# A change to a kernel

A Trainium2 kernel in raw Bass. Each change is traced through the code before it is run; then its result is given, and at the end why.

## The inputs

From the reference program:

~~~python
kernel_name = 'mk_xattn_ffn_d1_seqx_r4_43d380'
~~~

The reference program's inputs, by name, type and shape:

~~~text
x: float32 [4, 512, 512]
ctx_512: float32 [4, 512, 128]
L0_xattn_W_k: float32 [128, 128]
L0_xattn_b_k: float32 [128]
L0_xattn_ln_gamma: float32 [512]
L0_xattn_ln_beta: float32 [512]
L0_ffn_Wg: float32 [8, 512, 512]
L0_ffn_Wu: float32 [8, 512, 512]
L0_ffn_Wd: float32 [8, 512, 512]
L0_ffn_Ga: float32 [2, 512, 64]
L0_ffn_Gb: float32 [2, 64, 512]
L0_ffn_Ua: float32 [2, 512, 64]
L0_ffn_Ub: float32 [2, 64, 512]
L0_ffn_Da: float32 [2, 512, 64]
L0_ffn_Db: float32 [2, 64, 512]
L0_ffn_Wr: float32 [512, 8]
L0_ffn_temperature: float32 [1]
~~~

## The kernel

This version passes the check below. Parts that the changes do not touch are left out, as marked.

~~~python
import math
from contextlib import ExitStack
import concourse.bass as bass
from concourse import mybir
B, S, D = 4, 512, 512
C = 128
E, F, R = 8, 512, 64
P = 128
KT = D // P
FT = F // P
TT = S // P
NBLK = B
LORA_EXPERTS = 2
POSITIONS = E
PLAIN = E - LORA_EXPERTS
PAIRS = ((0, 1), (2, 3))
FIRST_HALF = -1
EARLIER = FT
UNIT_CREDIT = 2
BLOCK_CREDIT = 4
GOLDEN_CENTER = 1.0 / math.e
GOLDEN_LOWER = 0.5 - math.log(4.0 / 3.0)
Z_LOWER = math.log(GOLDEN_LOWER / (1.0 - GOLDEN_LOWER))
Z_UPPER = 2.0 ** -23
SCALE = 512.0 ** -0.5
LN_EPS = 1e-5
SIM_EPS = 1e-6
EPS_OF_VAR = SIM_EPS / SCALE ** 2
ROUTER_STEPS = 14
OUT_BANK = [0, 1]
SIM_BANK = [2, 3, 0, 1]
STEPS = 2 * (POSITIONS - 1)
SWAP = POSITIONS - 1
GATE, UP = 0, 1
BANK_B, BANK_C = 1, 2
COMBO = {1: 2, 2: 3, 3: 7, 4: 1, 5: 4, 6: 5, 7: 6}
C12, C11, C22, C21 = 0, 1, 2, 3
DOWN_ORDER = (0, 2, 1, 3)
LORA_JOBS = ((0, 2), (0, 0), (0, 1), (1, 2), (1, 0), (1, 1))
HALF = S // 2
FIRST, SECOND, WHOLE = slice(0, HALF), slice(HALF, S), slice(0, S)
def xattn_ffn_kernel(nc, x, xT, ctxT, wkT, bk, gamma, beta, wg, wu, wd, loraT, lora, wr, temperature, out):
    fp32 = mybir.dt.float32
    f32r = mybir.dt.float32r
    ALU = mybir.AluOpType
    ACT = mybir.ActivationFunctionType
    AX = mybir.AxisListType
    with ExitStack() as ctx:
        def sb(name, shape, dt=fp32):
            return ctx.enter_context(nc.sbuf_tensor(name, shape, dt))
        def sem(name):
            return ctx.enter_context(nc.semaphore(name))
        arena_at = nc.sbuf_base + (-nc.sbuf_base) % 32
        arena = sb("arena", [P, (32 + 64 + 72 + 16 + 16) * 256])
        KB = 1024
        def at(name, kb, shape, dt=fp32):
            return nc.alloc_sbuf_tensor_at(name, shape, dt, offset=arena_at + int(kb * KB))
# ... lines 58 to 83 left out
        wd_lo = at("wd_lo", 160, [P, FT, D], f32r)
        wd_hi = at("wd_hi", 136, [P, FT, D], f32r)
        mids = [at(f"mids{h}", kb, [P, FT, S]) for h, kb in enumerate((176, 152))]
        mids_lo = [at(f"mids_lo{h}", kb, [P, FT, S], f32r) for h, kb in enumerate((176, 152))]
        mids_hi = [at(f"mids_hi{h}", kb, [P, FT, S], f32r) for h, kb in enumerate((168, 144))]
# ... lines 89 to 94 left out
        x_spill = nc.dram_tensor("x_spill", [2, 2, P, KT * S], fp32, kind="Internal").ap()
        x21_spill = nc.dram_tensor("x21_spill", [P, 2 * S], fp32, kind="Internal").ap()
        acc_spill = nc.dram_tensor("acc_spill", [P, 2 * TT * D], fp32, kind="Internal").ap()
        merged = nc.dram_tensor("merged", [LORA_EXPERTS, 3, 512, 512], fp32, kind="Internal").ap()
# ... lines 99 to 128 left out
        rw = sb("rw", [P, B * TT * E])
        def in_raw(first, n):
            return w_raw[:, :, :, :].rearrange("p m k c -> p (m k c)")[:, first * 512:(first + n) * 512]
# ... lines 132 to 139 left out
        def xn(a, t):
            return xn_first[:, t, :] if a == 0 else x_cols[:, t, :]
# ... lines 142 to 144 left out
        tiles = ctx.enter_context(nc.psum_tensor("tiles", [P, 4, 512], fp32))
        gate_up = ctx.enter_context(nc.psum_tensor("gate_up", [P, 4, 512], fp32))
# ... lines 147 to 211 left out
        stored = sem("stored")
# ... lines 213 to 237 left out
        mids_lo_made = sem("mids_lo_made")
        d_mm = sem("d_mm")
        d_added = sem("d_added")
        merged_stored = sem("merged_stored")
        def reach(eng, s, count):
            if not isinstance(count, int) or count > 0:
                eng.wait_ge(s, count)
        def tile_of(a, t):
            return xacc[:, bass.ds((a * TT + t) * D, D)]
        def plain(ap):
            return ap.bitcast(fp32)
        def logitsT_of(a):
            return logitsT_last if a == B - 1 else logitsT_early
        def first_raw(m):
            return first_raw_all[:, (1 + m) * KT * S:(2 + m) * KT * S].rearrange("p (k i) -> p k i", k=KT)
        def block_of(xT, a):
            return xT[:, a * KT * S:(a + 1) * KT * S].rearrange("p (k i) -> p k i", k=KT)
        def expert_of(k):
            s = 1 + k % SWAP
            return s + LORA_EXPERTS if s < PLAIN else s - PLAIN
        def weights_of(k, m):
            e = expert_of(k)
            return merged[e, m, :, :] if e < LORA_EXPERTS else (wg, wu, wd)[m][e, :, :]
        def x_operand(i, kt):
            cols = slice(kt * S, (kt + 1) * S)
            if i in (4, 5, 6):
                return tx_hi[:, i - 4, cols], tx_lo[:, i - 4, cols]
            first = {1: 0, 2: 2, 7: KT, 3: KT + 2}[i] + kt
            cols = slice(first * S, (first + 1) * S)
            return xT_hi[:, cols], xT_lo[:, cols]
        def mids_before(j):
            k, q = j // 4, j % 4
            if q == 3:
                return 8 * k + C11 + 1
            return 8 * k - 4 + C11 + 1
        def gate_bank(j):
            return gate_up[:, 3 * (j % 2), :]
        def rows_of(bank):
            return bank.rearrange("p (h c) -> p h c", h=2)
        block = ctx.enter_context(nc.Block())
        @block.sync
        def _(sp):
            def load_x(a):
                sp.dma_start(xacc[:, a * TT * D:(a + 1) * TT * D].rearrange("p (t c) -> p t c", t=TT),
                             x[a, :, :].rearrange("(t p) c -> p t c", p=P)).then_inc(x_loaded, 16)
            def load_piece(j):
                k, m, f = j // 4, j % 4 // 2, j % 2
                source = weights_of(k, m).rearrange("(k p) f -> p k f", p=P)
                for g, cols in ((0, f + 2), (1, f)):
                    sp.dma_start(piece[j % 3][:, 2 * g:2 * g + 2, :].rearrange("p g (k c) -> p (g k) c", k=2),
                                 source[:, :, cols * P:(cols + 1) * P]).then_inc(piece_loaded[j % 3], 16)
            def load_next_piece(j):
                if j < 4 * STEPS:
                    sp.wait_ge(p_mm[4], j - 2)
                    load_piece(j)
            def load_wd(k):
                sp.dma_start(wd_raw[:, :, :], weights_of(k, 2).rearrange("(k p) f -> p k f", p=P)).then_inc(wd_loaded, 16)
            def load_lora_base(job):
                e, m = LORA_JOBS[job]
                sp.dma_start(lora_w[:, :, :], (wg, wu, wd)[m][e, :, :].rearrange("(k p) f -> p k f", p=P)).then_inc(lora_loaded, 16)
            def load_lora_factors(job):
                e, m = LORA_JOBS[job]
                for rows in (slice(0, R), slice(R, 2 * R)):
                    sp.dma_start(lora_a[rows, :], loraT[m, e, :, :]).then_inc(lora_loaded, 16)
                    sp.dma_start(lora_b[rows, :], lora[m, e, :, :]).then_inc(lora_loaded, 16)
            def store_acc(a):
                half = slice((a - 2) * TT * D, (a - 1) * TT * D)
                sp.wait_ge(acc_done, BLOCK_CREDIT + (a + 1) * TT)
                sp.dma_start(acc_spill[:, half], xacc[:, a * TT * D:(a + 1) * TT * D]).then_inc(acc_stored[a - 2], 16)
            def store_merged(job):
                e, m = LORA_JOBS[job]
                sp.wait_ge(lora_added, 2 * job + 2)
                sp.dma_start(merged[e, m, :, :].rearrange("(k p) f -> p k f", p=P), lora_w[:, :, :]).then_inc(merged_stored, 16)
            def store_out(i, count):
                sp.wait_ge(d_added, count)
                sp.dma_start(out[i // TT, (i % TT) * P:(i % TT + 1) * P, :], xacc[:, i * D:(i + 1) * D])\
                  .then_inc(stored, 16)
            def load_xT(a):
                sp.dma_start(x_cols, xT[a, :, :].rearrange("(k p) i -> p k i", p=P)).then_inc(xT_loaded, 16)
            def load_context(a):
                sp.dma_start(ctxT_sb, ctxT[a, :, :]).then_inc(ctx_loaded, 16)
            def load_xT0(h):
                cols = slice(h * HALF, (h + 1) * HALF)
                sp.dma_start(x_cols[:, :, cols], xT[0, :, cols].rearrange("(k p) i -> p k i", p=P)).then_inc(xT0_loaded[h], 16)
            def load_x0(ts):
                for t in ts:
                    sp.dma_start(xacc[:, t * D:(t + 1) * D], x[0, t * P:(t + 1) * P, :]).then_inc(x0_loaded[t], 16)
# ... lines 325 to 349 left out
            def store_x(a):
                sp.wait_ge(xT_lo_ready, (a + 1) * TT)
                for part, xT_part in enumerate((xT_hi, xT_lo)):
                    sp.dma_start(x_spill[a - 2, part, :, :], plain(xT_part[:, a * KT * S:(a + 1) * KT * S])).then_inc(x_stored, 16)
            def quadrant(b, part, first):
                return x_spill[b, part, :, first * S:(first + 2) * S]
            def load_back(slot, source):
                sp.dma_start(x_back[:, slot, :], source).then_inc(x_back_loaded, 16)
# ... lines 358 to 377 left out
            for k in range(1, STEPS):
# ... lines 379 to 394 left out
                    sp.dma_start(x21_spill, x_back[:, 2, :]).then_inc(x21_stored, 16)
                    sp.wait_ge(sums_made, 7)
                    sp.wait_ge(x21_stored, 16)
                    load_back(3, quadrant(1, 0, 2))
                    load_back(2, quadrant(1, 1, 2))
                if k != SWAP:
                    load_next_piece(4 * k + 4)
                sp.wait_ge(d_mm, 8 * k)
                load_wd(k)
                if k == SWAP:
                    for i in range(2 * TT):
                        store_out(i, 8 * (k - 1) + i + 1)
                    sp.wait_ge(x_ready, 8)
                    sp.dma_start(xacc[:, 2 * TT * D:], acc_spill).then_inc(acc_loaded, 16)
                    load_next_piece(4 * k + 4)
                if k == SWAP - 1:
                    sp.wait_ge(sums_made, 8)
                    load_back(2, x21_spill)
                load_next_piece(4 * k + 5)
                if k < len(LORA_JOBS):
                    store_merged(k)
            for i in range(2 * TT):
                store_out(2 * TT + i, 8 * (STEPS - 1) + i + 1)
            sp.wait_ge(stored, 16 * B * TT)
        @block.gpsimd
        def _(pool):
            nc.gpsimd.memset(ident[:, :], 0.0).then_inc(consts_made, 1)
            nc.gpsimd.memset(below[:, :, :], 1.0).then_inc(consts_made, 1)
            nc.gpsimd.memset(neg_half[:, :], -0.5).then_inc(consts_made, 1)
            nc.gpsimd.memset(fold[:, :], 0.0).then_inc(consts_made, 1)
            nc.gpsimd.memset(zt[:, 0, :], 0.0).then_inc(zeros_made, 1)
            pool.wait_ge(consts_made, 4)
            nc.gpsimd.affine_select(out=ident[:, :], in_=ident[:, :], compare_op=ALU.not_equal, fill=1.0,
                                    base=0, pattern=[[-1, P]], channel_multiplier=1).then_inc(masks_made, 1)
            nc.gpsimd.affine_select(out=below[:, :, :], in_=below[:, :, :], compare_op=ALU.is_gt, fill=0.0,
                                    base=0, pattern=[[1, E], [-1, E]], channel_multiplier=0).then_inc(masks_made, 1)
            for i in range(2):
                nc.gpsimd.affine_select(out=fold[:, :], in_=fold[:, :], compare_op=ALU.not_equal, fill=1.0,
                                        base=-i * E, pattern=[[-1, E]], channel_multiplier=1).then_inc(masks_made, 1)
                pool.wait_ge(masks_made, i + 3)
            pool.sem_inc(lo_made, UNIT_CREDIT)
            def inverse_root(a, i):
                pool.wait_ge(var_ready[i], a + 2)
                nc.gpsimd.tensor_tensor(rstd[:, i, :], var[:, i, :], neg_half[:, :], ALU.pow)\
                  .then_inc(rstd_ready[i], 1)
            def half_inverse_root(h, i):
                cols = slice(2 * h, 2 * h + 2)
                pool.wait_ge(var_ready[i], h + 1)
                nc.gpsimd.tensor_tensor(rstd[:, i, cols], var[:, i, cols], neg_half[:, cols], ALU.pow)\
                  .then_inc(rstd_ready[i], 1)
            def mean_shift(made, cols=slice(0, TT)):
                pool.wait_ge(rstd_ready[2], made)
                pool.wait_ge(neg_mean_made, made)
                nc.gpsimd.tensor_tensor(shift[:, cols], neg_mean[:, cols], rstd[:, 2, cols], ALU.mult).then_inc(shift_ready, 1)
            def low_part(n, f, tokens=WHOLE):
                pool.wait_ge(hi_made, n * FT + f + 1 + EARLIER)
                if tokens == WHOLE:
                    pool.wait_ge(down_mm, n * TT + BLOCK_CREDIT)
                nc.gpsimd.tensor_tensor(mid_lo[:, f, tokens], mid[:, f % 2, tokens], plain(mid_hi[:, f, tokens]),
                                        ALU.subtract).then_inc(lo_made, 1)
            def first_gate_up_low_parts(pieces):
                for f in pieces:
                    cols = slice(f * P, (f + 1) * P)
                    pool.wait_ge(w_hi_made, f + 1)
                    for m in range(2):
                        ins = nc.gpsimd.tensor_tensor(w_lo[:, m, :, cols], first_raw(m)[:, :, cols],
                                                      plain(w_hi[:, m, :, cols]), ALU.subtract)
                    ins.then_inc(w_gu_ready, 1)
            def first_down_low_part(k):
                pool.wait_ge(w_hi_made, 5)
                ins = nc.gpsimd.tensor_tensor(w_lo[:, 2, k, :], first_raw(2)[:, k, :], plain(w_hi[:, 2, k, :]), ALU.subtract)
                if k == FT - 1:
                    ins.then_inc(w_d_ready, 1)
            def load_again(b, first, product):
                pool.wait_ge(p_mm[product], 4 * SWAP)
                cols = slice((b * KT + first) * S, (b * KT + first + 2) * S)
                for part, xT_part in enumerate((xT_hi, xT_lo)):
                    pool.dma_start(xT_part[:, cols], x_spill[b, part, :, first * S:(first + 2) * S].bitcast(f32r)).then_inc(x_again[product], 16)
# ... lines 473 to 482 left out
            for f in range(FT):
                first_down_low_part(f)
            def first_expert(n, tokens=WHOLE):
                low_part(n, 0, tokens)
                inverse_root(n + 1, 1)
                low_part(n, 1, tokens)
                low_part(n, 2, tokens)
                inverse_root(n + 1, 2)
                mean_shift(n + 3)
                low_part(n, 3, tokens)
# ... lines 493 to 502 left out
        def _(act):
# ... lines 504 to 508 left out
            def split_gate_up(g, f, src):
                cols = slice(f * P, (f + 1) * P)
                for m in range(2):
                    ins = nc.scalar.activation(w_hi[:, m, :, cols], src(m)[:, :, cols], ACT.Copy)
                ins.then_inc(w_hi_made, 1)
            def split_down(src):
                nc.scalar.activation(w_hi[:, 2, :, :], src(2), ACT.Copy).then_inc(w_hi_made, 1)
            def raw(m):
                return w_raw[:, m, :, :]
            def unit(n, f, tokens=WHOLE):
                u = n * FT + f + EARLIER
                act.wait_ge(gu_mm, u + 1)
                act.wait_ge(mid_made, u - 1 + UNIT_CREDIT)
                nc.scalar.activation(silu[:, f % 2, tokens], gate_up[:, 2 * (f % 2), tokens], ACT.Silu)\
                  .then_inc(silu_made, 1)
                act.wait_ge(mid_made, u + 1 + UNIT_CREDIT)
                if tokens == WHOLE:
                    act.wait_ge(down_mm, n * TT + BLOCK_CREDIT)
                nc.scalar.activation(mid_hi[:, f, tokens], mid[:, f % 2, tokens], ACT.Copy).then_inc(hi_made, 1)
            def center_context(a):
                act.wait_ge(ctx_sum_made, a + 1)
                reach(act, kv_mm, 2 * a)
                nc.scalar.activation(ctx_centered, ctxT_sb, ACT.Identity, scale=float(S), bias=neg_ctx_sum[:, 0:1])\
                  .then_inc(ctx_centered_made, 1)
            def copy_kv(a):
                act.wait_ge(kv_mm, 2 * a + 1)
                act.wait_ge(out_mm, 2 * a)
                nc.scalar.activation(kv, gate_up[:, 2, :].rearrange("p (j d) -> p j d", j=4), ACT.Copy, scale=1.0 / S)\
                  .then_inc(kv_ready, 1)
            def copy_kvT(a):
                act.wait_ge(kv_mm, 2 * a + 2)
                reach(act, sim_mm, a * TT)
                nc.scalar.activation(kvT, gate_up[:, 3, :], ACT.Identity, bias=bk_col[:, 0:1]).then_inc(kvT_ready, 1)
            def copy_outT(a, banks, hs=range(2)):
                for h in hs:
                    act.wait_ge(out_mm, 2 * a + h + 1)
                    nc.scalar.activation(outT[:, h * HALF:(h + 1) * HALF], banks[:, OUT_BANK[h], 0:HALF], ACT.Copy)\
                      .then_inc(outT_ready, 1)
            def router_functions(a):
                act.wait_ge(logits_read, a + 1)
                nc.scalar.activation(tanh_z[:, :, :], z[:, :, :], ACT.Tanh, scale=0.5).then_inc(router_act, 1)
                act.wait_ge(router_act, 4 * a + 1)
                nc.scalar.activation(dist[:, :, :], tanh_z[:, :, :], ACT.Abs, scale=0.5, bias=half_less_center[:, 0:1])\
                  .then_inc(router_act, 1)
                act.wait_ge(router_act, 4 * a + 2)
                nc.scalar.activation(w_zone[:, :, :], dist[:, :, :], ACT.Exp, scale=-1.0 / 0.1).then_inc(router_act, 1)
                nc.scalar.activation(fb[:, :, :], dist[:, :, :], ACT.Exp, scale=-1.0 / 0.3).then_inc(router_act, 1)
            def exps(a, pair):
                for t in pair:
                    act.wait_ge(max_ready, a * TT + t + 1)
                    nc.scalar.activation(zt[:, t, :], zt[:, t, :], ACT.Exp, bias=negmax[:, t:t + 1],
                                         accum_out=esum[:, t:t + 1]).then_inc(exp_done, 1)
            def normalise(a, t, out_after, made):
                act.wait_ge(shift_ready, made)
                if t == 0 and a > 0:
                    if out_after:
                        act.wait_ge(out_mm, 2 * a + 4)
                    else:
                        act.wait_ge(transposed, a * TT)
                nc.scalar.activation(xn(a, t), tile_of(a, t), ACT.Identity, scale=rstd[:, 2, t:t + 1], bias=shift[:, t:t + 1])\
                  .then_inc(xn_ready, 1)
            def x_high_part(a, t, bank):
                act.wait_ge(transposed, a * TT + t + 1)
                nc.scalar.activation(block_of(xT_hi, a)[:, :, t * P:(t + 1) * P],
                                     bank.rearrange("p (k i) -> p k i", k=KT), ACT.Copy).then_inc(xT_hi_ready, 1)
            def lora_high_parts(q):
                act.wait_ge(lora_loaded, 80 * q + 80)
                nc.scalar.activation(lora_a_split[:, :], lora_a[:, :], ACT.Copy).then_inc(lora_hi, 1)
                nc.scalar.activation(lora_b_hi[:, :], lora_b[:, :], ACT.Copy).then_inc(lora_hi, 1)
# ... lines 578 to 607 left out
            act.wait_ge(center_made, 1)
            def first_expert(n, more, tokens=WHOLE):
                if more:
                    center_context(n + 2)
# ... lines 612 to 636 left out
            def t_high_part(to, source, made):
                act.wait_ge(t_made, made)
                nc.scalar.activation(to, source, ACT.Copy).then_inc(t_hi_made, 1)
# ... lines 640 to 643 left out
            def piece_high_part(j):
                if j < 4 * STEPS:
                    act.wait_ge(piece_summed[j % 3], 4 * (j // 3) + 4)
                    nc.scalar.activation(piece_hi[j % 3][:, :, :], piece[j % 3][:, 1:8, :], ACT.Copy)\
                       .then_inc(piece_hi_made, 1)
            def wd_high_part(k):
                act.wait_ge(wd_loaded, 16 * k + 16)
                nc.scalar.activation(wd_hi[:, :, :], wd_raw[:, :, :], ACT.Copy).then_inc(wd_hi_made, 1)
            def copy_p1(j):
                act.wait_ge(p_mm[1], j + 1)
                if j % 4 in (1, 2):
                    act.wait_ge(gates_made, 8 * (j // 4) + 4 * (j % 4 - 1) + C11 + 1)
                else:
                    reach(act, mids_made, mids_before(j))
                nc.scalar.activation(gate_up[:, BANK_C, :], gate_bank(j), ACT.Copy).then_inc(s1_made, 1)
            def copy_p5(j):
                act.wait_ge(p_mm[5], j + 1)
                reach(act, c_made[C22], j)
                nc.scalar.activation(p5_sb[:, :], gate_up[:, BANK_B, :], ACT.Copy).then_inc(p5_made, 1)
            def copy_u2(j):
                act.wait_ge(p_mm[6], j + 1)
                reach(act, c_made[C12], j)
                nc.scalar.activation(u2_sb, rows_of(gate_bank(j)), ACT.Copy).then_inc(u2_made, 1)
            def gate_silu(k, m, c):
                j = 4 * k + m
                if c == C21:
                    act.wait_ge(p_mm[4], j + 1)
                    nc.scalar.activation(gates[m][:, c, :], gate_bank(j), ACT.Silu).then_inc(gates_made, 1)
                elif c == C11:
                    act.wait_ge(p_mm[2], j + 1)
                    nc.scalar.activation(gates[m][:, c, :], gate_up[:, BANK_C, :], ACT.Silu).then_inc(gates_made, 1)
                else:
                    act.wait_ge(c_made[c], j + 1)
                    nc.scalar.activation(gates[m][:, c, :], gates[m][:, c, :], ACT.Silu).then_inc(gates_made, 1)
            def mid_high_part(k, m, c):
                act.wait_ge(mids_made, 8 * k + 4 * m + c + 1)
                h, f = 1 if c in (C12, C22) else 0, m if c in (C12, C11) else m + 2
                nc.scalar.activation(mids_hi[h][:, f, :], mids[h][:, f, :], ACT.Copy).then_inc(mids_hi_made, 1)
# ... lines 682 to 778 left out
        def _(dve):
            dve.sem_inc(mid_made, UNIT_CREDIT)
            dve.sem_inc(acc_done, BLOCK_CREDIT)
            def set_eps(i, half, eps):
                nc.vector.memset(var[:, i, 2 * half:2 * half + 2], eps).then_inc(eps_set[i], 1)
            def spread(i, mv, a, scale, eps, plus=None):
                dve.wait_ge(bn_done[i], (a + 1) * TT)
                set_eps(i, 1, eps)
                for t in range(TT):
                    nc.vector.bn_aggr(mv[:, t, :], bn[:, t, :]).then_inc(mv_done[i], 1)
                dve.wait_ge(eps_set[i], 2 * a + 2)
                dve.wait_ge(mv_done[i], (a + 1) * TT)
                if i == 2:
                    nc.vector.tensor_scalar(neg_mean[:, :], mv[:, :, 0], -1.0, None, ALU.mult).then_inc(neg_mean_made, 1)
                nc.vector.scalar_tensor_tensor(var[:, i, :], mv[:, :, 1], scale, var[:, i if plus is None else plus, :],
                                               ALU.mult, ALU.add).then_inc(var_ready[i], 1)
            def x_low_part(a, t, bank):
                dve.wait_ge(xT_hi_ready, a * TT + t + 1)
                cols = slice(t * P, (t + 1) * P)
                nc.vector.tensor_tensor(block_of(xT_lo, a)[:, :, cols], bank.rearrange("p (k i) -> p k i", k=KT),
                                        plain(block_of(xT_hi, a)[:, :, cols]), ALU.subtract).then_inc(xT_lo_ready, 1)
            def half_stats(h, i, mv, scale, eps, source, plus=None):
                pair = slice(2 * h, 2 * h + 2)
                for t in PAIRS[h]:
                    if i == 0:
                        dve.wait_ge(x0_loaded[t], 16)
                    else:
                        dve.wait_ge(sim_mm if i == 1 else x2_ready, t + 1)
                    nc.vector.bn_stats(bn[:, t, :], source(t)).then_inc(bn_done[i], 1)
                dve.wait_ge(bn_done[i], 2 * h + 2)
# ... lines 809 to 815 left out
                if i == 2:
                    nc.vector.tensor_scalar(neg_mean[:, pair], mv[:, pair, 0], -1.0, None, ALU.mult).then_inc(neg_mean_made, 1)
                nc.vector.scalar_tensor_tensor(var[:, i, pair], mv[:, pair, 1], scale, var[:, i if plus is None else plus, pair],
                                               ALU.mult, ALU.add).then_inc(var_ready[i], 1)
            def context_sum(a):
                dve.wait_ge(ctx_loaded, 16 * a + 16)
                reach(dve, ctx_centered_made, a)
                nc.vector.tensor_reduce(neg_ctx_sum[:, :], ctxT_sb, AX.X, ALU.add, negate=True).then_inc(ctx_sum_made, 1)
            def x_stats(a):
                dve.wait_ge(x_loaded, 16 * a)
                set_eps(0, 0, EPS_OF_VAR * LN_EPS)
                for t in range(TT):
                    nc.vector.bn_stats(bn[:, t, :], tile_of(a, t)).then_inc(bn_done[0], 1)
                spread(0, mv1, a, EPS_OF_VAR, EPS_OF_VAR * LN_EPS)
            def sim_scores(a, logits_of=None):
                for t in range(TT):
                    dve.wait_ge(sim_mm, a * TT + t + 1)
                    if t == 0:
                        dve.wait_ge(var_ready[0], a + 2)
                        set_eps(1, 0, 0.0)
                    if t == 1 and logits_of is not None:
                        read_logits(logits_of, gate_up)
                    nc.vector.bn_stats(bn[:, t, :], tiles[:, SIM_BANK[t], :]).then_inc(bn_done[1], 1)
                spread(1, mv2, a, 1.0, 0.0, plus=0)
                read_scores(range(TT))
            def read_scores(ts):
                for t in ts:
                    nc.vector.scalar_tensor_tensor(zt[:, t, :], tiles[:, SIM_BANK[t], :], mv2[:, t, 0:1], gamma_sb[:, :],
                                                   ALU.subtract, ALU.mult).then_inc(sim_read, 1)
            def sim_norm(a, pair, rstd_count=None):
                dve.wait_ge(rstd_ready[1], a + 2 if rstd_count is None else rstd_count)
                for t in pair:
                    dve.wait_ge(sim_read, a * TT + t + 1)
                    nc.vector.scalar_tensor_tensor(zt[:, t, :], zt[:, t, :], rstd[:, 1, t:t + 1], beta_sb[:, :],
                                                   ALU.mult, ALU.add).then_inc(z_ready, 1)
            def row_maxima(a, pair):
                for t in pair:
                    dve.wait_ge(z_ready, a * TT + t + 1)
                    nc.vector.tensor_reduce(negmax[:, t:t + 1], zt[:, t, :], AX.X, ALU.max, negate=True)\
                      .then_inc(max_ready, 1)
            def add_attention(a, ts=range(TT)):
                for t in ts:
                    dve.wait_ge(exp_done, a * TT + t + 1)
                    nc.vector.reciprocal(rsum[:, t:t + 1], esum[:, t:t + 1]).then_inc(rsum_ready, 1)
                    dve.wait_ge(rsum_ready, a * TT + t + 1)
                    nc.vector.scalar_tensor_tensor(tile_of(a, t), zt[:, t, :], rsum[:, t:t + 1], tile_of(a, t),
                                                   ALU.mult, ALU.add).then_inc(x2_ready, 1)
            def ln2_stats(a):
                dve.wait_ge(x2_ready, a * TT + TT)
                set_eps(2, 0, LN_EPS)
                for t in range(TT):
                    nc.vector.bn_stats(bn[:, t, :], tile_of(a, t)).then_inc(bn_done[2], 1)
                spread(2, mv3, a, 1.0, LN_EPS)
            def read_logitsT(a, banks):
                dve.wait_ge(logitsT_mm, a + 1)
                nc.vector.tensor_scalar(logitsT_of(a), banks[0:2 * E, 2, :], inv_temp[0:2 * E, 0:1], None, ALU.mult)\
                  .then_inc(logitsT_read, 1)
            def read_logits(a, banks):
                dve.wait_ge(logits_mm, a + 1)
                nc.vector.tensor_scalar(z[:, :, :], banks[:, 3, 0:TT * E].rearrange("p (t e) -> p t e", t=TT),
                                        1.0, None, ALU.mult).then_inc(logits_read, 1)
            def router(a):
                count = [0]
                def step(ins):
                    ins.then_inc(router_dve, 1)
                    count[0] += 1
                    dve.wait_ge(router_dve, a * ROUTER_STEPS + count[0])
                def over_experts(v):
                    return v[:, :, None].broadcast_to([P, TT, E])
# ... lines 885 to 911 left out
                ins.then_inc(rw_ready, 1)
            def unit(n, f, tokens=WHOLE):
                u = n * FT + f + EARLIER
                dve.wait_ge(silu_made, u + 1)
                dve.wait_ge(lo_made, u - 1 + UNIT_CREDIT)
                nc.vector.tensor_tensor(mid[:, f % 2, tokens], silu[:, f % 2, tokens], gate_up[:, 2 * (f % 2) + 1, tokens],
                                        ALU.mult).then_inc(mid_made, 1)
            def accumulate(n, b, s):
                for t in range(TT):
                    dve.wait_ge(down_mm, n * TT + t + 1 + BLOCK_CREDIT)
                    nc.vector.scalar_tensor_tensor(tile_of(b, t), tiles[:, t, :],
                                                   rw[:, bass.ds((b * TT + t) * E + s, 1)], tile_of(b, t),
                                                   ALU.mult, ALU.add).then_inc(acc_done, 1)
            def split_gate_up(g, f, src):
                cols = slice(f * P, (f + 1) * P)
                dve.wait_ge(w_hi_made, g * 5 + f + 1)
                for m in range(2):
                    ins = nc.vector.tensor_tensor(w_lo[:, m, :, cols], src(m)[:, :, cols], plain(w_hi[:, m, :, cols]),
                                                  ALU.subtract)
                ins.then_inc(w_gu_ready, 1)
            def split_down(g, src):
                dve.wait_ge(w_hi_made, g * 5 + 5)
                nc.vector.tensor_tensor(w_lo[:, 2, :, :], src(2), plain(w_hi[:, 2, :, :]), ALU.subtract)\
                  .then_inc(w_d_ready, 1)
            def raw(m):
                return w_raw[:, m, :, :]
            def lora_a_low_part(job):
                dve.wait_ge(lora_hi, 2 * job + 2)
                nc.vector.tensor_tensor(lora_a_split[R:2 * R, :], lora_a[R:2 * R, :], plain(lora_a_split[R:2 * R, :]),
                                        ALU.subtract).then_inc(lora_a_split_done, 1)
            def add_lora(job):
                dve.wait_ge(lora_mm, job + 1)
                for h in range(2):
                    part = lora_w[:, 2 * h:2 * h + 2, :]
                    nc.vector.tensor_tensor(part, part, tiles[:, 2 * h:2 * h + 2, :], ALU.add).then_inc(lora_added, 1)
            def piece_sums(j):
                if j >= 4 * STEPS:
                    return
                w = piece[j % 3]
                a21, a22, a11, a12, s1, s2, s3, s4 = (w[:, i, :] for i in range(8))
                dve.wait_ge(piece_loaded[j % 3], 32 * (j // 3 + 1))
                nc.vector.tensor_tensor(s1, a21, a22, ALU.add).then_inc(piece_summed[j % 3], 1)
                nc.vector.tensor_tensor(s3, a11, a21, ALU.subtract).then_inc(piece_summed[j % 3], 1)
                dve.wait_ge(piece_summed[j % 3], 4 * (j // 3) + 1)
                nc.vector.tensor_tensor(s2, s1, a11, ALU.subtract).then_inc(piece_summed[j % 3], 1)
                dve.wait_ge(piece_summed[j % 3], 4 * (j // 3) + 3)
                nc.vector.tensor_tensor(s4, a12, s2, ALU.subtract).then_inc(piece_summed[j % 3], 1)
            def piece_low_part(j):
                if j >= 4 * STEPS:
                    return
                dve.wait_ge(piece_hi_made, j + 1)
                for first, last in ((1, 5), (5, 8)):
                    ins = nc.vector.tensor_tensor(piece_lo[j % 3][:, first:last, :], piece[j % 3][:, first:last, :],
                                                  plain(piece_hi[j % 3][:, first - 1:last - 1, :]), ALU.subtract)
                ins.then_inc(piece_ready[j % 3], 1)
            def wd_low_part(k):
                dve.wait_ge(wd_hi_made, k + 1)
                for h in range(2):
                    part = slice(2 * h, 2 * h + 2)
                    ins = nc.vector.tensor_tensor(wd_lo[:, part, :], wd_raw[:, part, :], plain(wd_hi[:, part, :]),
                                                  ALU.subtract)
                ins.then_inc(wd_ready, 1)
            def c_target(k, which, m, c):
                if which == GATE:
                    return gates[m][:, c, :]
                h, f = 1 if c in (C12, C22) else 0, m if c in (C12, C11) else m + 2
                return mids[h][:, f, :]
            def combine(k, which, m, c):
                j = 4 * k + 2 * which + m
                target = c_target(k, which, m, c)
                if c == C12:
                    dve.wait_ge(u2_made, j + 1)
                    dve.wait_ge(p_mm[3], j + 1)
                    ins = nc.vector.tensor_tensor(rows_of(target), u2_sb, rows_of(gate_up[:, BANK_B, :]), ALU.add)
                else:
                    dve.wait_ge(p5_made, j + 1)
                    dve.wait_ge(p_mm[7], j + 1)
                    ins = nc.vector.tensor_tensor(target, p5_sb[:, :], gate_bank(j), ALU.add)
                ins.then_inc(c_made[c], 1)
            def make_mid(k, m, c):
                j = 4 * k + 2 + m
                target = c_target(k, UP, m, c)
                dve.wait_ge(gates_made, 8 * k + 4 * m + c + 1)
                if c == C21:
                    dve.wait_ge(p_mm[4], j + 1)
                    nc.vector.tensor_tensor(target, gates[m][:, c, :], gate_bank(j), ALU.mult).then_inc(mids_made, 1)
                elif c == C11:
                    dve.wait_ge(p_mm[2], j + 1)
                    ins = nc.vector.tensor_tensor(target, gates[m][:, c, :], gate_up[:, BANK_C, :], ALU.mult)
                    ins.then_inc(mids_made, 1)
                else:
                    dve.wait_ge(c_made[c], j + 1)
                    nc.vector.tensor_tensor(target, gates[m][:, c, :], target, ALU.mult).then_inc(mids_made, 1)
            def add_down(k, h):
                b, s = 2 * (k // SWAP) + h, 1 + k % SWAP
                for t in range(TT):
                    dve.wait_ge(d_mm, 8 * k + 4 * h + t + 1)
                    nc.vector.scalar_tensor_tensor(tile_of(b, t), tiles[:, t, :],
                                                   rw[:, (b * TT + t) * E + s:(b * TT + t) * E + s + 1], tile_of(b, t),
                                                   ALU.mult, ALU.add).then_inc(d_added, 1)
            def difference(to, left, right):
                nc.vector.tensor_tensor(to, left, right, ALU.subtract).then_inc(t_made, 1)
            def t_low_part(made, to, source, hi):
                dve.wait_ge(t_hi_made, made)
                nc.vector.tensor_tensor(to, source, plain(hi), ALU.subtract).then_inc(x_ready, 1)
            t3 = slice(KT * S, KT * S + 2 * S)
            def x_sum(to, a, first):
                cols = slice((a * KT + first) * S, (a * KT + first + 2) * S)
                nc.vector.tensor_tensor(tx_sum[:, to, :], plain(xT_hi[:, cols]), plain(xT_lo[:, cols]), ALU.add)\
                  .then_inc(sums_made, 1)
            def back_sum(to, other, loaded):
                dve.wait_ge(x_back_loaded, 16 * loaded)
                nc.vector.tensor_tensor(x_back[:, to, :], x_back[:, to, :], x_back[:, other, :], ALU.add).then_inc(sums_made, 1)
            def mid_low_part(k, m, c):
                dve.wait_ge(mids_hi_made, 8 * k + 4 * m + c + 1)
                h, f = 1 if c in (C12, C22) else 0, m if c in (C12, C11) else m + 2
                nc.vector.tensor_tensor(mids_lo[h][:, f, :], mids[h][:, f, :], plain(mids_hi[h][:, f, :]), ALU.subtract)\
                  .then_inc(mids_lo_made, 1)
            def lora_b_low_part(job):
                nc.vector.tensor_tensor(lora_b_lo[:, :], lora_b[:, :], plain(lora_b_hi[:, :]), ALU.subtract)\
                  .then_inc(lora_b_split_done, 1)
# ... lines 1033 to 1039 left out
            def scores_of(t):
                return tiles[:, SIM_BANK[t], :]
            def x_of(t):
                return tile_of(0, t)
# ... lines 1044 to 1071 left out
            dve.wait_ge(inv_temp_made, 1)
            def first_expert(n, more, tokens=WHOLE):
                a = n + 1
                if more:
# ... lines 1076 to 1226 left out
                mid_low_part(k, 0, C11)
                piece_low_part(j + 4)
                mid_low_part(k, 0, C22)
                if k != 0:
                    wd_low_part(k)
                if lora:
                    add_lora(k)
                make_mid(k, 0, C21)
                combine(k, UP, 1, C12)
                mid_low_part(k, 0, C21)
                make_mid(k, 1, C12)
            k = STEPS - 1
            combine(k, UP, 1, C22)
            make_mid(k, 1, C11)
            mid_low_part(k, 1, C12)
            make_mid(k, 1, C22)
            mid_low_part(k, 1, C11)
            mid_low_part(k, 1, C22)
            make_mid(k, 1, C21)
            mid_low_part(k, 1, C21)
            add_down(k, 0)
            add_down(k, 1)
        @block.tensor
        def _(pe):
            pe.sem_inc(down_mm, BLOCK_CREDIT)
            def three_passes(dst, w_h, w_l, x_h, x_l, first, last):
                nc.tensor.matmul(dst, w_h, x_h, start=first, stop=False)
                nc.tensor.matmul(dst, w_h, x_l, start=False, stop=False)
                return nc.tensor.matmul(dst, w_l, x_h, start=False, stop=last)
            def project_kv(a):
                pe.wait_ge(ctx_centered_made, a + 1)
                for j in range(4):
                    ins = nc.tensor.matmul(gate_up[:, 2, j * C:(j + 1) * C], ctx_centered[:, j * P:(j + 1) * P], wkT_sb,
                                           start=True, stop=True)
                ins.then_inc(kv_mm, 1)
            def project_kvT(a):
                nc.tensor.matmul(gate_up[:, 3, :], wkT_sb, ctxT_sb, start=True, stop=True).then_inc(kv_mm, 1)
            def transpose_tile(dst, src):
                for k in range(KT):
                    ins = nc.tensor.transpose(dst[:, k * P:(k + 1) * P], src[:, k * P:(k + 1) * P], ident[:, :])
                ins.then_inc(transposed, 1)
            def x_times_kv(a, h, banks):
                if a == 0:
                    pe.wait_ge(xT0_loaded[h], 16)
                else:
                    pe.wait_ge(xT_loaded, 16 * a)
                pe.wait_ge(kv_ready, a + 1)
                for j in range(4):
                    ins = nc.tensor.matmul(banks[:, OUT_BANK[h], 0:HALF], kv[:, j, :],
                                           x_cols[:, j, h * HALF:(h + 1) * HALF], start=(j == 0), stop=(j == 3))
                ins.then_inc(out_mm, 1)
            def scores(a, t):
                pe.wait_ge(kvT_ready, a + 1)
                pe.wait_ge(outT_ready, 2 * a + (1 if t < 2 else 2))
                nc.tensor.matmul(tiles[:, SIM_BANK[t], :], outT[:, t * P:(t + 1) * P], kvT, start=True, stop=True)\
                  .then_inc(sim_mm, 1)
            def transpose_x2(a, t, bank):
                pe.wait_ge(xn_ready, a * TT + t + 1)
                transpose_tile(bank, xn(a, t))
            def route(a, banks):
                for k in range(KT):
                    nc.tensor.matmul(banks[0:2 * E, 2, :], wr_split[:, k, :], block_of(xT_hi, a)[:, k, :],
                                     start=(k == 0), stop=False)
                    ins = nc.tensor.matmul(banks[0:2 * E, 2, :], wr_split[:, k, :], block_of(xT_lo, a)[:, k, :],
                                           start=False, stop=(k == KT - 1))
                ins.then_inc(logitsT_mm, 1)
            def logits(a, banks):
                pe.wait_ge(logitsT_read, a + 1)
                for t in range(TT):
                    ins = nc.tensor.matmul(banks[:, 3, t * E:(t + 1) * E], logitsT_of(a)[:, t * P:(t + 1) * P], fold[:, :],
                                           start=True, stop=True)
                ins.then_inc(logits_mm, 1)
            def unit(n, b, f, tokens=WHOLE, tiles_made=None):
                pe.wait_ge(mid_made, n * FT + f - 1 + EARLIER + UNIT_CREDIT)
                p = f % 2
# ... lines 1302 to 1318 left out
            def down(n, f):
                pe.wait_ge(lo_made, n * FT + f + 1 + EARLIER + UNIT_CREDIT)
                for t in range(TT):
                    if f == 0:
                        pe.wait_ge(acc_done, n * TT + t + 1)
                    toks = slice(t * P, (t + 1) * P)
                    ins = three_passes(tiles[:, t, :], mid_hi[:, f, toks], mid_lo[:, f, toks],
                                       w_hi[:, 2, f, :], w_lo[:, 2, f, :], f == 0, f == FT - 1)
                    if f == FT - 1:
                        ins.then_inc(down_mm, 1)
            def low_rank(job):
                pe.wait_ge(lora_a_split_done, job + 1)
                pe.wait_ge(lora_b_split_done, job + 1)
                if job:
                    pe.wait_ge(d_added, 8 * job)
                else:
                    pe.wait_ge(acc_done, B * TT + BLOCK_CREDIT)
                for k in range(4):
                    rows = slice(k * P, (k + 1) * P)
                    nc.tensor.matmul(tiles[:, k, :], lora_a_split[:, rows], lora_b_hi[:, :], start=True, stop=False)
                    ins = nc.tensor.matmul(tiles[:, k, :], lora_a_split[:, rows], lora_b_lo[:, :], start=False, stop=True)
                ins.then_inc(lora_mm, 1)
            def product(j, i, dst, first=False, last=False):
                hi, lo = piece_hi[j % 3], piece_lo[j % 3]
                for kt in range(2):
                    cols = slice(kt * P, (kt + 1) * P)
                    w_h, w_l = hi[:, COMBO[i] - 1, cols], lo[:, COMBO[i], cols]
                    x_h, x_l = x_operand(i, kt)
                    nc.tensor.matmul(dst, w_h, x_h, start=first and kt == 0, stop=False, skip_group_check=True)
                    nc.tensor.matmul(dst, w_l, x_h, start=False, stop=False, skip_group_check=True)
                    ins = nc.tensor.matmul(dst, w_h, x_l, start=False, stop=last and kt == 1, skip_group_check=True)
                ins.then_inc(p_mm[i], 1)
            def fourth(j):
                pe.wait_ge(c_made[C22], j + 1)
                product(j, 4, gate_bank(j), last=True)
            def quad(j, pending):
                k = j // 4
                swap = k == SWAP and j % 4 == 0
                start = j == 0
                pe.wait_ge(piece_ready[j % 3], j // 3 + 1)
                if j >= 2:
                    before = j - 2
                    if before % 4 < 2:
                        pe.wait_ge(gates_made, 8 * (before // 4) + 4 * (before % 4) + 4)
                    else:
                        pe.wait_ge(mids_made, 8 * (before // 4) + 4 * (before % 4 - 2) + 4)
                if swap:
                    pe.wait_ge(x_again[1], 32)
                product(j, 1, gate_bank(j), first=True)
                reach(pe, c_made[C12], j)
                if start:
                    pe.wait_ge(x_ready, 3)
                if swap:
                    pe.wait_ge(x_ready, 5)
                product(j, 5, gate_up[:, BANK_B, :], first=True)
                if pending:
                    fourth(j - 1)
                pe.wait_ge(s1_made, j + 1)
                if swap:
                    pe.wait_ge(x_ready, 6)
                product(j, 6, gate_bank(j))
                pe.wait_ge(p5_made, j + 1)
                if swap:
                    pe.wait_ge(x_again[3], 32)
                product(j, 3, gate_up[:, BANK_B, :], last=True)
                if swap:
                    pe.wait_ge(x_again[2], 32)
                product(j, 2, gate_up[:, BANK_C, :], last=True)
                pe.wait_ge(u2_made, j + 1)
                if swap:
                    pe.wait_ge(x_ready, 7)
                product(j, 7, gate_bank(j))
                if start:
                    pe.wait_ge(x_ready, 4)
                if swap:
                    pe.wait_ge(x_ready, 8)
            def down_half(k, h, pending):
                pe.wait_ge(wd_ready, k + 1)
                r = 2 * k + h
                if r == 0:
                    pe.wait_ge(acc_done, B * TT + BLOCK_CREDIT)
                if h == 0 and k < len(LORA_JOBS):
                    pe.wait_ge(lora_added, 2 * k + 2)
                for i, f in enumerate(DOWN_ORDER):
                    pe.wait_ge(mids_lo_made, 8 * k + 2 * i + 2 - h)
                    for t in range(TT):
                        if i == 0 and r > 0:
                            pe.wait_ge(d_added, 4 * (r - 1) + t + 1)
                        toks = slice(t * P, (t + 1) * P)
                        ins = three_passes(tiles[:, t, :], mids_hi[h][:, f, toks], mids_lo[h][:, f, toks],
                                           wd_hi[:, f, :], wd_lo[:, f, :], i == 0, i == FT - 1)
                        if i == FT - 1:
                            ins.then_inc(d_mm, 1)
                    if i == 0 and pending is not None:
                        fourth(pending)
            pe.wait_ge(zeros_made, 1)
            for i in range(8):
                nc.tensor.matmul(gate_up[:, 0, 0:P], zt[:, 0, 0:P], zt[:, 0, 0:P], start=True, stop=True)
            pe.wait_ge(wk_loaded, 16)
            pe.wait_ge(ctx_loaded, 16)
            project_kv(0)
            project_kvT(0)
            for h in range(2):
                x_times_kv(0, h, tiles)
                for t in PAIRS[h]:
                    scores(0, t)
            project_kv(1)
            project_kvT(1)
            for h in range(2):
                x_times_kv(1, h, gate_up)
            pe.wait_ge(masks_made, 4)
            for t in PAIRS[0]:
                pe.wait_ge(sim_read, t + 1)
                transpose_x2(0, t, tiles[:, SIM_BANK[t], :])
            pe.wait_ge(outT_ready, 4)
            pe.wait_ge(kvT_ready, 2)
            for f in range(FT):
# ... lines 1436 to 1440 left out
                unit(FIRST_HALF, 0, f, FIRST, 2 if f == 0 else None)
            def first_expert(n, more, tokens=WHOLE):
                a = n + 1
                unit(n, n, 0, tokens, n * TT + TT)
# ... lines 1445 to 1492 left out
                j = 4 * k
                if k == 0:
                    quad(j, False)
                    quad(j + 1, True)
                    quad(j + 2, True)
                elif k == SWAP:
                    down_half(k - 1, 0, j - 1)
                    quad(j, False)
                    down_half(k - 1, 1, j)
                    quad(j + 1, False)
                    quad(j + 2, True)
                else:
                    quad(j, True)
                    down_half(k - 1, 0, j)
                    quad(j + 1, False)
                    down_half(k - 1, 1, j + 1)
                    quad(j + 2, False)
                if k < len(LORA_JOBS):
                    low_rank(k)
                quad(j + 3, True)
            down_half(STEPS - 1, 0, 4 * STEPS - 1)
            down_half(STEPS - 1, 1, None)
def kernel(**inputs):
    import numpy as _np
    import concourse.bacc as _bacc
    from concourse import mybir as _mybir
    from concourse.bass_utils import run_bass_kernel_spmd as _run
    def ffn(name):
        return _np.asarray(inputs["L0_ffn_" + name])
    given = {
        "x": inputs["x"],
        "xT": _np.asarray(inputs["x"]).transpose(0, 2, 1),
        "ctxT": _np.asarray(inputs["ctx_512"]).transpose(0, 2, 1),
        "wkT": _np.asarray(inputs["L0_xattn_W_k"]).T,
        "bk": inputs["L0_xattn_b_k"],
        "gamma": inputs["L0_xattn_ln_gamma"],
        "beta": inputs["L0_xattn_ln_beta"],
        "wg": ffn("Wg"), "wu": ffn("Wu"), "wd": ffn("Wd"),
        "loraT": _np.stack([ffn(n).transpose(0, 2, 1) for n in ("Ga", "Ua", "Da")]),
        "lora": _np.stack([ffn(n) for n in ("Gb", "Ub", "Db")]),
        "wr": ffn("Wr"),
        "temperature": ffn("temperature"),
    }
    nc = _bacc.Bacc("TRN2", target_bir_lowering=False, num_devices=1)
    arrays, args = {}, []
    for name, value in given.items():
        a = _np.ascontiguousarray(value)
        arrays[f"in_{name}_dram"] = a
        args.append(nc.dram_tensor(f"in_{name}_dram", a.shape, _mybir.dt.from_np(a.dtype), kind="ExternalInput").ap())
    args.append(nc.dram_tensor("out_0_dram", (B, S, D), _mybir.dt.float32, kind="ExternalOutput").ap())
    xattn_ffn_kernel(nc, *args)
    r = _run(nc, [arrays], core_ids=[0])
    return r.results[0]["out_0_dram"]
~~~

## The check

Each version is built for the chip and then run in the instruction-level simulator with its race detector on. The run must end, and the outputs must be finite and agree with the reference within bounds. A version can fail by a data race, a semaphore race, a deadlock, NaN or inf, wrong values, a read of memory that it has not written, or a refusal by the build. The simulator fills memory that was never written with NaN and refuses most reads of bytes that still belong to an earlier tile. The race detector takes semaphore waits and drains, with what follows from them, as order. Queue order serves between TensorE's matmuls and transposes, except in the row-tile case below; on another engine it does not order a compute instruction's write after an earlier compute instruction's read, whatever the distance. It also counts as data races, when nothing orders them, two engines on one PSUM bank and 32-partition quadrant, reads included; two matmuls from different row tiles of one tiling mode into one bank and quadrant; and two Pool instructions in which different Q7 cores both read or both write the same 16 partitions, the cores being counted from each operand's start partition. A wait on an engine's compute instruction covers its earlier compute instructions. Most reads of SBUF or PSUM bytes last written under another tensor's name are refused, padding included.

## Change 1, to the kernel above

~~~diff
--- before.py
+++ after.py
@@ -272,6 +272,8 @@
             return 8 * k - 4 + C11 + 1
         def gate_bank(j):
             return gate_up[:, 3 * (j % 2), :]
+        def last_bank(t, cols):
+            return gate_up[:, 0, cols] if cols == SECOND else tiles[:, t, cols]
         def rows_of(bank):
             return bank.rearrange("p (h c) -> p h c", h=2)
         block = ctx.enter_context(nc.Block())
@@ -413,9 +415,12 @@
                 load_next_piece(4 * k + 5)
                 if k < len(LORA_JOBS):
                     store_merged(k)
-            for i in range(2 * TT):
+            for i in range(2 * TT - 1):
                 store_out(2 * TT + i, 8 * (STEPS - 1) + i + 1)
-            sp.wait_ge(stored, 16 * B * TT)
+            for i, cols in enumerate((FIRST, SECOND)):
+                sp.wait_ge(d_added, 8 * STEPS + i)
+                sp.dma_start(out[B - 1, (TT - 1) * P:TT * P, cols], tile_of(B - 1, TT - 1)[:, cols]).then_inc(stored, 16)
+            sp.wait_ge(stored, 16 * (B * TT + 1))
         @block.gpsimd
         def _(pool):
             nc.gpsimd.memset(ident[:, :], 0.0).then_inc(consts_made, 1)
@@ -1002,9 +1007,9 @@
                 else:
                     dve.wait_ge(c_made[c], j + 1)
                     nc.vector.tensor_tensor(target, gates[m][:, c, :], target, ALU.mult).then_inc(mids_made, 1)
-            def add_down(k, h):
+            def add_down(k, h, count=TT):
                 b, s = 2 * (k // SWAP) + h, 1 + k % SWAP
-                for t in range(TT):
+                for t in range(count):
                     dve.wait_ge(d_mm, 8 * k + 4 * h + t + 1)
                     nc.vector.scalar_tensor_tensor(tile_of(b, t), tiles[:, t, :],
                                                    rw[:, (b * TT + t) * E + s:(b * TT + t) * E + s + 1], tile_of(b, t),
@@ -1245,7 +1250,13 @@
             make_mid(k, 1, C21)
             mid_low_part(k, 1, C21)
             add_down(k, 0)
-            add_down(k, 1)
+            add_down(k, 1, TT - 1)
+            b, s, t = 3, 1 + k % SWAP, TT - 1
+            col = (b * TT + t) * E + s
+            for i, cols in enumerate((FIRST, SECOND)):
+                dve.wait_ge(d_mm, 8 * k + 8 + i)
+                nc.vector.scalar_tensor_tensor(tile_of(b, t)[:, cols], last_bank(t, cols), rw[:, col:col + 1], tile_of(b, t)[:, cols],
+                                               ALU.mult, ALU.add).then_inc(d_added, 1)
         @block.tensor
         def _(pe):
             pe.sem_inc(down_mm, BLOCK_CREDIT)
@@ -1411,6 +1422,18 @@
                             ins.then_inc(d_mm, 1)
                     if i == 0 and pending is not None:
                         fourth(pending)
+            def last_down_half():
+                k = STEPS - 1
+                pe.wait_ge(mids_lo_made, 8 * k + 7)
+                for t in range(TT):
+                    pe.wait_ge(d_added, 8 * k + t + 1)
+                    toks = slice(t * P, (t + 1) * P)
+                    for cols in (WHOLE,) if t < TT - 1 else (FIRST, SECOND):
+                        bank = last_bank(t, cols)
+                        for i, f in enumerate(DOWN_ORDER):
+                            ins = three_passes(bank, mids_hi[1][:, f, toks], mids_lo[1][:, f, toks],
+                                               wd_hi[:, f, cols], wd_lo[:, f, cols], i == 0, i == FT - 1)
+                        ins.then_inc(d_mm, 1)
             pe.wait_ge(zeros_made, 1)
             for i in range(8):
                 nc.tensor.matmul(gate_up[:, 0, 0:P], zt[:, 0, 0:P], zt[:, 0, 0:P], start=True, stop=True)
@@ -1511,7 +1534,7 @@
                     low_rank(k)
                 quad(j + 3, True)
             down_half(STEPS - 1, 0, 4 * STEPS - 1)
-            down_half(STEPS - 1, 1, None)
+            last_down_half()
 def kernel(**inputs):
     import numpy as _np
     import concourse.bacc as _bacc
~~~

### Trace

1. Hunks, in order.
- Helper `last_bank(t, cols)`: `gate_up[:, 0, cols]` for SECOND, otherwise `tiles[:, t, cols]`.
- SP tail: 7 `store_out` calls, then two half-row stores on `d_added` 112 and 113; the final wait is `stored` at 16*17.
- `add_down` gets `count=TT`.
- DVE tail: `add_down(k, 1, TT - 1)`, then two half-width accumulates, waiting `d_mm` at 8k+8 and 8k+9.
- PE: new `last_down_half`, which touches `tiles` banks 0 to 3, `gate_up` bank 0, `mids_hi[1]`, `mids_lo[1]`, `wd_hi`, `wd_lo`, `d_mm`.
- PE tail: the call replaces `down_half(STEPS - 1, 1, None)`.

2. Constants. STEPS = 14, so the last k = 13 and 8k = 104. SWAP = 7, B*TT = 16. FIRST = 0:256, SECOND = 256:512, WHOLE = 0:512. Slice equality compares bounds, so only SECOND selects `gate_up`. For t = 0, 1, 2, `last_bank(t, WHOLE)` is `tiles[:, t, 0:512]`. For t = 3 it is `tiles[:, 3, 0:256]`, then `gate_up[:, 0, 256:512]`.

3. Waits removed with `down_half(13, 1, None)`. The old call waited `wd_ready` at 14, `mids_lo_made` at 105, 107, 109, 111, and `d_added` at 4*26+t+1 = 105+t. The `wd_ready` wait is gone from the new function. Is `wd_lo` still covered? `down_half(STEPS - 1, 0, 4 * STEPS - 1)` runs just before on the PE queue and begins with `pe.wait_ge(wd_ready, k + 1)`, 14. `wd_low_part` itself waits `wd_hi_made`, so `wd_hi` is covered as well. No later `load_wd` exists. Closed.

4. Does one `mids_lo_made` wait at 111 cover all four f of h = 1? The four are C12 and C22 for m = 0 and m = 1, giving f = 0, 2, 1, 3. The m = 0 low parts are 105 to 108. The last DVE block issues `mid_low_part(k, 1, C12)`, `(k, 1, C11)`, `(k, 1, C22)`, `(k, 1, C21)`, which are 109 to 112. C22 of m = 1 is 111, and 8*13+7 = 111. The high parts are covered because each low part waits `mids_hi_made`. Moreover `down_half(13, 0)` already waited 8k+2*3+2 = 112. Closed.

5. Reuse of `tiles`. `add_down(13, 0)` reads `tiles[:, t, :]` and raises `d_added` to 105+t. The new PE loop waits `d_added` at 8k+t+1 = 105+t before the first matmul of each t. The first trip, t = 0, waits 105; the last, t = 3, waits 108. This is the same threshold as before. While PE writes bank t, DVE may read bank t+1, a different bank, which the Trainium skill's PSUM page allows.

6. Is `gate_up` bank 0 free when the SECOND matmul of t = 3 starts? `gate_bank(j)` is bank 0 for even j, so its last user is j = 54 (k = 13, UP, m = 0).
- ACT `copy_p1(54)`: PE waited `s1_made` at 55 in `quad(54)`.
- ACT `copy_u2(54)`: PE waited `u2_made` at 55 in `quad(54)`.
- DVE `combine` for C22 at j = 54 and DVE `make_mid(13, 0, C21)` read bank 0. The latter gives `mids_made` 108; ACT's high part waits on it and `mid_low_part(13, 0, C21)`, count 108, waits on that. PE has waited 111, which covers these and the earlier DVE instructions.
- `gate_silu(13, 0, C21)` reads bank 0 for j = 52; `quad(54)` waits for `gates_made` at 108, 8*13+0+4.
- PE's `fourth(54)` is issued in `quad(55, True)`, earlier on the same queue. `fourth(55)` goes to bank 3.
No reader remains. Closed.

7. Does the second half disturb the first half's sum? With start=True a matmul clears the written-bits of the entire bank, per the Trainium skill's PSUM page. The halves lie in different banks (`tiles` 3, `gate_up` 0), and each group of 12 matmuls (4 f times 3 passes) runs uninterrupted with start on the first and stop on the last. The group opened in bank 0 by `product(54, 1, ..., first=True)` was closed by product 4 with `last=True`. Stale columns 0:256 of bank 0 are never read again.

8. PSUM collision at the tail. DVE reads `tiles[:, 3, 0:256]` after `d_mm` 112 while PE may be writing `gate_up` bank 0. Had SECOND stayed in `tiles` bank 3 this would collide; it does not, so the banks differ. DVE reads `gate_up[:, 0, 256:512]` only after `d_mm` 113, PE's last instruction.

9. `d_mm` count. After k = 12: 104. `down_half(13, 0)`: 105 to 108. New: t = 0, 1, 2 give 109, 110, 111; the halves of t = 3 give 112 and 113. `ins.then_inc` sits inside the cols loop and outside the f loop, so one increment per group. DVE waits 8k+4+t+1 = 109, 110, 111, then 112 and 113. Matching.

10. `d_added` and stores. `add_down(13, 0)` gives 105 to 108, three of h = 1 give 109 to 111, the halves 112 and 113. SP: `store_out(8 + i, 105 + i)` for i = 0..6 ends at tile 14 and 111. Then 8*14+0 = 112 and 113. `stored`: 8 at SWAP, 7, and 2 make 17, times 16 = 272 = 16*(16+1). All values are reachable, only the complete total is waited on, and no intermediate value serves as a wait.

11. Does the first half-row store race with the second accumulate? The store reads xacc columns 7680 to 7935; DVE then writes 7936 to 8191. Disjoint. Destination `out[3, 384:512, cols]` is disjoint too. Together with tiles 8 to 14, every output row is written.

12. In-place read of `tile_of(3, 3)` on DVE: the previous write was `add_down(12, 1)`, t = 3, count 104. The first half waits `d_mm` 112, which PE raises after waiting `d_added` 108, above 104. So the read-after-write is ordered by semaphores, not by queue. The second half is behind the same wait.

13. Scalars and names. b = 3, 2*(13//7)+1 = 3. s = 1+13%7 = 7. col = 15*8+7 = 127, the last column of `rw` (128 wide). In DVE, `k` is set to STEPS - 1 before use. The visible nested functions bind their own `b`, `s`, `t`, `cols`. The left-out lines of `router` and `first_expert` are not shown.

14. Operand legality. Output [128, 256] fp32, within one bank; moving `wd_hi[:, f, cols]` is [128, 256], stationary [128, 128]. DVE takes one PSUM tensor input, one SBUF tensor input and a [P, 1] scalar, all at partition 0, writing SBUF. `tile_of(...)[:, cols]` sub-slices an access pattern, as `first_raw(m)[:, :, cols]` does. Closed.

15. Deadlock check. PE at t = 0 needs `d_added` 105, which needs `d_mm` 105 from `down_half(13, 0)`, already issued. DVE reaches `add_down(k, 0)` after low part 112, which needs only `fourth(55)` inside `down_half(13, 0)` and earlier work. In its tail SP waits only for DVE and, last, for its own stores. No cycle.

16. Weighing. No fault was found. The riskiest new access is the PE write into `gate_up` bank 0, closed by `pe.wait_ge(mids_lo_made, 8 * k + 7)` together with the earlier `s1_made` and `u2_made` waits. The sums keep the same pass and f order. The forecast is that the version passes; the remaining doubt lies in left-out lines.

Verdict before the run: it passes the check (chance of passing: 95 in 100).

### Result

The version passed the check. It also gave the right result on a Trainium2 chip.

## Why change 1 passed

A near version failed with a data race:

~~~text
PsumBankConflict: PSUM bank conflict (core 0): DVE READ(tiles) and the earlier PE WRITE(tiles) both use PSUM bank 3, partitions 0-31, and nothing orders them: the earlier instruction is PE instruction #4616 and engine DVE is only synchronized with PE instructions through #4604.
Prior Instruction I-9963 :  PE Matmult out=[dt.float32@tiles_set+1792:[[2048, 128], [1, 256]]] in=[dt.float32r@wd_hi_84_set+1792:[[2048, 128], [1, 256]], dt.float32r@mids_lo1_88_set+1920:[[2048, 128], [1, 128]]] start_tensor_calc=False stop_tensor_calc=True tile_size=(128, 128) tile_position=(0, 0)  update:S[d_mm]++1
[cut]
~~~

From that version to this one:

~~~diff
--- before.py
+++ after.py
@@ -273,4 +273,6 @@
         def gate_bank(j):
             return gate_up[:, 3 * (j % 2), :]
+        def last_bank(t, cols):
+            return gate_up[:, 0, cols] if cols == SECOND else tiles[:, t, cols]
         def rows_of(bank):
             return bank.rearrange("p (h c) -> p h c", h=2)
@@ -1254,5 +1256,5 @@
             for i, cols in enumerate((FIRST, SECOND)):
                 dve.wait_ge(d_mm, 8 * k + 8 + i)
-                nc.vector.scalar_tensor_tensor(tile_of(b, t)[:, cols], tiles[:, t, cols], rw[:, col:col + 1], tile_of(b, t)[:, cols],
+                nc.vector.scalar_tensor_tensor(tile_of(b, t)[:, cols], last_bank(t, cols), rw[:, col:col + 1], tile_of(b, t)[:, cols],
                                                ALU.mult, ALU.add).then_inc(d_added, 1)
         @block.tensor
@@ -1428,6 +1430,7 @@
                     toks = slice(t * P, (t + 1) * P)
                     for cols in (WHOLE,) if t < TT - 1 else (FIRST, SECOND):
+                        bank = last_bank(t, cols)
                         for i, f in enumerate(DOWN_ORDER):
-                            ins = three_passes(tiles[:, t, cols], mids_hi[1][:, f, toks], mids_lo[1][:, f, toks],
+                            ins = three_passes(bank, mids_hi[1][:, f, toks], mids_lo[1][:, f, toks],
                                                wd_hi[:, f, cols], wd_lo[:, f, cols], i == 0, i == FT - 1)
                         ins.then_inc(d_mm, 1)
~~~

The easiest place to break was the last output tile. It is now computed as two column halves, and DVE accumulates the first half while PE is still computing the second.

The deciding rule comes from the check, and the PSUM page agrees: two engines must not use one bank and quadrant unordered, even at disjoint columns. `return gate_up[:, 0, cols] if cols == SECOND else tiles[:, t, cols]` keeps the halves apart. FIRST goes to `tiles` bank 3 and SECOND to `gate_up` bank 0.

The near version used `tiles[:, t, cols]` for both. Its message names a PE write at `tiles_set+1792`, which is 3*512+256, the SECOND half of bank 3. That instruction, #4616, closes its group and raises `d_mm`. DVE was synchronized only through #4604, 12 matmuls earlier, exactly one group of 4 f times 3 passes. The DVE read is therefore likely the FIRST one, made after `d_mm` 112.

The borrowed bank is free. Its last product tile is j = 54. PE waited for `s1_made` and `u2_made` at 55. The final bank-0 read, in `make_mid(k, 0, C21)`, precedes low part 108, and PE has waited for 111. The SECOND read waits for `d_mm` 113.

The trace in hindsight. The forecast was right. Step 8 decided it: it named the bank 3 collision that the near version shows, and the bank split that avoids it. Step 6 closed the other half by showing that bank 0 has no reader left. Recounted: `mids_lo_made` 111 and 112, `d_added` 105 to 113, `d_mm` 109 to 113, `stored` 272, xacc columns 7680 to 8191, and `rw` column 127 of 128 all hold. Steps 4 and 6 lean partly on left-out lines for the DVE order of the m = 0 parts, though the printed counts fix 105 to 108. The pass settles the doubt about left-out lines for this build, and the separate chip run gave the right result.

To carry over. When one PSUM output is split so that one engine reads a part while PE computes the rest, check that the parts lie in different banks (or at least in different 32-partition quadrants), since disjoint columns do not suffice. Then check that every earlier reader of the borrowed bank is covered by a wait on PE.
